# A change to a kernel

A Trainium2 kernel in raw Bass for eight cores. Each change is traced through the code before it is run; then its result is given, and at the end why.

## The inputs

The reference program's inputs, by name, type and shape, before any split over the cores:

~~~text
L0_attn_x: float32 [8, 512, 256]
L0_attn_norm_w: float32 [256]
L0_attn_norm_b: float32 [256]
L0_attn_in_w: float32 [256, 1024]
L0_attn_in_b: float32 [1024]
L0_attn_conv_w: float32 [512, 4]
L0_attn_conv_b: float32 [512]
L0_attn_bc_w: float32 [512, 32]
L0_attn_bc_b: float32 [32]
L0_attn_dtr_w: float32 [512, 16]
L0_attn_dtr_b: float32 [16]
L0_attn_dt_w: float32 [16, 512]
L0_attn_dt_b: float32 [512]
L0_attn_out_w: float32 [512, 256]
L0_attn_out_b: float32 [256]
L0_ffn_wqkv: float32 [2, 256, 1536]
L0_ffn_q_scale: float32 [2, 64]
L0_ffn_k_scale: float32 [2, 64]
L0_ffn_wo: float32 [2, 512, 256]
L0_ffn_ln_g: float32 [2, 256]
L0_ffn_ln_b: float32 [2, 256]
L0_ffn_w1: float32 [2, 256, 1364]
L0_ffn_b1: float32 [2, 1364]
L0_ffn_w2: float32 [2, 682, 256]
L0_ffn_b2: float32 [2, 256]
L1_attn_Wq: float32 [256, 1024]
L1_attn_Wk: float32 [256, 1024]
L1_attn_Wv: float32 [256, 1024]
L1_attn_Wf: float32 [256, 1024]
L1_attn_Wb: float32 [256, 16]
L1_attn_A_log: float32 [16]
L1_attn_dt_bias: float32 [1024]
L1_attn_Wg: float32 [256, 1024]
L1_attn_bg: float32 [1024]
L1_attn_Wo: float32 [1024, 256]
L1_attn_norm_w: float32 [64]
L1_ffn_W1: float32 [1024, 256]
L1_ffn_W2: float32 [256, 1024]
L1_ffn_ln_g: float32 [256]
L1_ffn_ln_b: float32 [256]
L1_ffn_router_W: float32 [128, 256]
L1_ffn_router_b: float32 [128]
L1_ffn_raw_U: float32 [128, 256]
L1_ffn_raw_V: float32 [128, 256]
L1_ffn_gamma: float32 [1, 1, 256]
~~~

## The kernel

This version passes the check below. Parts that the changes do not touch are left out, as marked.

~~~python
from contextlib import ExitStack
import numpy as np
import concourse.bass as bass
from concourse import mybir
F32 = mybir.dt.float32
BF16 = mybir.dt.bfloat16
ACT = mybir.ActivationFunctionType
ALU = mybir.AluOpType
AX = mybir.AxisListType.X
P = 128
CORES = 8
B, L, H = 1, 512, 256
NT = L // P
HC = H // P
LN_EPS = 1e-5
INNER, NS, CONV, DTR = 512, 16, 4, 16
IC = INNER // P
DEPTH, NH, DH, WIN = 2, 8, 64, 128
FI = NH * DH
FC = FI // P
HID = int(H * 4 * 2 / 3)
UC = -(-HID // P)
# ... lines 23 to 25 left out
LH, LD = 16, 64
# ... lines 27 to 31 left out
    half = np.arange(0, DH, 2, dtype=np.float32)
# ... lines 33 to 38 left out
    scale = base[None, :] ** power[:, None]
    scale = np.concatenate([scale, scale], -1)
    sign = np.where(np.arange(DH) < DH // 2, -1.0, 1.0).astype(np.float32)
    cos, sin = np.cos(freqs), np.sin(freqs) * sign
# ... lines 43 to 47 left out
    after = (i[None, :] > i[:, None]).astype(np.float32)
    gap = np.maximum(i[None, :] - 1 - i[:, None], 0)
    steps = np.broadcast_to(i[None, :], (P, P))
    tail = (P - 1 - i)[:, None]
# ... lines 52 to 62 left out
        self.banks, self.filled_sem, self.emptied_sem = banks, filled, emptied
        self.place, self.by, self.nth, count = {}, [], [], {}
        for i, (key, engine) in enumerate(products):
# ... lines 66 to 70 left out
    def bank(self, key):
        return self.banks[self.place[key] % len(self.banks)]
    def claim(self, pe, key):
        before = self.place[key] - len(self.banks)
        if before >= 0:
            pe.wait_ge(self.emptied_sem[self.by[before]], self.nth[before])
        return self.bank(key)
    def filled(self, eng, key):
        eng.wait_ge(self.filled_sem, self.place[key] + 1)
        return self.bank(key)
    def emptied(self, eng, key):
        i = self.place[key]
        eng.wait_ge(self.emptied_sem[self.by[i]], self.nth[i])
# ... lines 84 to 100 left out
        for before, after in zip(homes, homes[1:]):
# ... lines 102 to 113 left out
    def hold(self, func):
        if func in self.SETS and self.SETS[func] != self.now:
            self.now = self.SETS[func]
            self.nc.scalar.preload_act_table_set(self.now)
class Chain:
    def __init__(self, eng, sem):
        self.eng, self.sem, self.count = eng, sem, 0
    def __call__(self, instruction):
        self.count += 1
        instruction.then_inc(self.sem, 1)
        self.eng.wait_ge(self.sem, self.count)
def split3(ap, n):
    return ap.rearrange("p (a b) -> p a b", a=n)
def spread(column, shape):
# ... lines 128 to 134 stand in the diff
HIDDEN_BANKS = UC // 2
def behind(g):
    return ATT[g - 2] if g >= 2 else None
POINTS = [(0, 0, "D")] + [tile + (part,) for tile in ATT[1:] for part in "ABCD"] + [("tail", i) for i in range(3)]
# ... lines 139 to 144 stand in the diff
def block_products():
    def hidden(l, t):
        return [(("h", l, t, b), "dve") for b in range(HIDDEN_BANKS)]
# ... lines 148 to 150 left out
    for g, (l, t) in enumerate(ATT):
# ... lines 152 to 168 stand in the diff
    out += [(("xb", f), "act") for f in range(IC)] + [(("z", f), "act") for f in range(IC)]
    out += [(("dt", c), "dve") for c in range(IC)] + [(("mean",), "dve")]
    return out
def stage_one(nc, ctx, block, ps, mem, w, consts):
    def sb(name, shape, dt=F32):
        return mem.new("one_" + name, shape, dt)
    def sem(name):
        return ctx.enter_context(nc.semaphore("one_" + name))
    ident = sb("ident", [P, P])[:]
# ... lines 178 to 182 left out
    wo = [sb(f"wo{l}", [P, FC, H]) for l in range(DEPTH)]
    w1 = [sb(f"w1_{l}", [P, HC, 2 * HID]) for l in range(DEPTH)]
    w2 = [sb(f"w2_{l}", [P, UC, H]) for l in range(DEPTH)]
    out_w = sb("out_w", [P, IC, H])
# ... lines 187 to 201 left out
    xf = sb("xf", [P, NT, H])
    xs = sb("xs", [P, NT, H])
    hT = sb("hT", [P, HC * (L + 1)])
    hT_write = hT[:, :].rearrange("p (c t) -> p c t", c=HC)[:, :, 0:L]
    qk = sb("qk", [P, 2, FI])
# ... lines 207 to 213 left out
    pT = hid[:, 0:NH * 2 * P].rearrange("p (h k q) -> p h k q", h=NH, k=2)
    u = hid[:, NH * 2 * P:NH * 2 * P + UC * P].rearrange("p (f t) -> p f t", f=UC)
    nT = hid[:, NH * 2 * P + UC * P:].rearrange("p (c t) -> p c t", c=HC)
    rope_table = hid[:, 0:4 * NT * DH]
    window_table = hid[:, 4 * NT * DH:4 * NT * DH + 2 * P]
    sq = sb("scratch", [P, 2, L])
    oT = sb("oT", [P, FC, P])
# ... lines 221 to 227 left out
    rsum = sb("rsum", [P, PAIRS, 2])
    xb = sb("xb", [P, IC, L + CONV - 1])
# ... lines 230 to 237 left out
    st = sb("st", [P, 2 * SLOTS, L])
    zT = st[:, 0:HC, :]
    decay = ps[:, DECAY_BANK:DECAY_BANK + 2, :]
    bcr_w = sb("bcr_w", [P, IC, 64 + DTR])
    dt_w = sb("dt_w", [DTR, INNER])
    turned = sb("turned", [P, L])
# ... lines 244 to 249 stand in the diff
    rope_ready = sem("rope_ready")
    setup_chain = sem("setup_chain")
    FB = Banks(block_products(), [ps[:, i, :] for i in range(FFN_BANKS)], sem("blk_filled"),
# ... lines 253 to 263 stand in the diff
    rstd_ready = sem("rstd_ready")
    xn_ready = sem("xn_ready")
    zn_ready = sem("zn_ready")
    opening = {name: sem("opening_" + name) for name in ("var", "xn", "zn")}
    logs_ready = sem("logs_ready")
    sq_ready = sem("sq_ready")
# ... lines 270 to 277 stand in the diff
    rwide_ready = sem("rwide_ready")
# ... lines 279 to 292 left out
    scanned = sem("scanned")
# ... lines 294 to 299 stand in the diff
    def columns(name):
# ... lines 301 to 303 left out
    x_rows = w["L0_attn_x"].rearrange("b (t p) h -> b p t h", p=P)
# ... lines 305 to 316 left out
        for part in range(2):
# ... lines 318 to 341 left out
    def loads_done(eng, *groups):
        for group in groups:
            eng.wait_ge(loaded[group], 16 * len(loads[group]))
# ... lines 345 to 348 left out
    def rows_free(sp, point):
        j = HALF_AT.get(point)
        if j is not None and j % 2 and (j + 7) // 2 < NS:
            load_row(sp, (j + 7) // 2)
# ... lines 353 to 363 stand in the diff
            for group in ORDER:
                for dst, src in loads[group]:
                    sp.dma_start(dst, src).then_inc(loaded[group], 16)
            sp.wait_ge(memset_done, 1)
            for g, (l, t) in enumerate(ATT):
# ... lines 369 to 385 left out
                if g == 7:
                    FB.filled(sp, ("v", 1, NT - 1))
# ... lines 388 to 393 stand in the diff
                sp.dma_start(xs[:, t, 0:P], xf[:, t, 0:P]).then_inc(shifted[l][t], 16)
                sp.dma_start(xs[1:P, t, P:H], xf[0:P - 1, t, P:H]).then_inc(shifted[l][t], 16)
                before = xf[P - 1:P, t - 1, P:H] if t else zero_row
# ... lines 397 to 407 stand in the diff
        def mm(out, lhsT, rhs, first, last):
            return pe.matmul(out, lhsT, rhs, start=first, stop=last)
        def close(product, banks):
            product.then_inc(banks.filled_sem, 1)
# ... lines 412 to 423 left out
        def ssm_project(name, first_chunk, chunks=range(IC)):
# ... lines 425 to 448 left out
        def ssm_row(point):
            j = HALF_AT.get(point)
            if j is None or j % 2 == 0 and j or j == HALVES - 1:
                return
            n = (j + 1) // 2
            if n == 0:
                pe.wait_ge(c_split, 1)
            bank = CB.claim(pe, ("Crow", n))
            close(mm(bank, pick3[:, n:n + 1].to_broadcast([64 + NS, P]), bc3[:, 0, :], True, True), CB)
# ... lines 458 to 501 left out
        def turn_p(l, t, pairs):
            g = l * NT + t
            for p in pairs:
                bank = FB.claim(pe, ("pT", l, t, p)).rearrange("p (h k q) -> p h k q", h=2, k=2)
                FB.emptied(pe, ("s", l, t, p))
                for h in range(2):
                    for k in range(0 if t else 1, 2):
                        last = pe.transpose(bank[:, h, k, :], sm[:, p, h, k * P:(k + 1) * P], ident)
                close(last, FB)
        def turn_sums(l, t):
            bank = FB.claim(pe, ("rb", l, t))
            pe.wait_ge(rwide_ready, l * NT + t + 1)
            for j in range(FC):
                last = pe.transpose(bank[:, j * P:(j + 1) * P], rwide[:, j * P:(j + 1) * P], ident)
            close(last, FB)
# ... lines 517 to 529 left out
        def attend_out(l, t):
            bank = FB.claim(pe, ("wo", l, t))
            FB.emptied(pe, ("oT", l, t))
            if t == 0:
                loads_done(pe, f"wo{l}")
# ... lines 535 to 540 stand in the diff
        def ffn_hidden(l, t):
# ... lines 542 to 554 left out
        def ffn_down(l, t):
            bank = FB.claim(pe, ("down", l, t))
            for f in range(UC):
                m = P if f < UC - 1 else LAST + 1 + l
                if f % 2 == 0:
                    FB.emptied(pe, ("h", l, t, f // 2))
                last = mm(bank[:, 0:H], u[0:m, f, :], w2[l][0:m, f, :], f == 0, f == UC - 1)
            close(last, FB)
# ... lines 563 to 571 left out
        for g, (l, t) in enumerate(ATT):
            ahead = ATT[g + 1] if g + 1 < TILES else None
            if g == 0:
                ssm_rates()
# ... lines 576 to 618 stand in the diff
            tables.hold(func)
            return nc.scalar.activation(out, src, func, **kw)
        def free(instruction, banks):
            instruction.then_inc(banks.emptied_sem["act"], 1)
# ... lines 623 to 676 left out
        def inverse_deviation(l, t):
            norms[0] += 1
            inverse_root(rstd[:, t:t + 1], var[:, t:t + 1], var_ready, norms[0], rstd_ready)
# ... lines 680 to 689 left out
        def decays(point):
            j = HALF_AT.get(point)
            if j is None:
                return
            if j == 0:
                write_decays(0)
            if j + 1 < HALVES:
                write_decays(j + 1)
        def features(l, t):
            src = FB.filled(act, ("hT", l, t))[:, 0:HC * P]
            free(run(hT_write[:, :, t * P:(t + 1) * P], split3(src, HC), ACT.Copy), FB)
        def square(l, t, i):
# ... lines 702 to 708 stand in the diff
        def turned_qk(l, t):
            for key, dst in ((("qT", l, t), qT[:]), (("kT", l, t), kT[:, (l * NT + t) % 2])):
                free(run(dst, split3(FB.filled(act, key), PAIRS), ACT.Copy), FB)
        def attention(l, t):
# ... lines 713 to 723 left out
            def take(p):
                src = FB.filled(act, ("pT", l, t, p)).rearrange("p (h k q) -> p h k q", h=2, k=2)
                k = 0 if t else 1
                first, last = score_heads(p)
                free(run(pT[:, first:last + 1:2, k:2, :], src[:, :, k:2, :], ACT.Copy), FB)
            ahead = ATT[g + 1] if g + 1 < TILES else None
            if ahead and ahead[0]:
# ... lines 731 to 758 stand in the diff
            free(run(oT[:], split3(src, FC), ACT.Copy), FB)
            decays((l, t, "C"))
            if ahead:
                turned_qk(*ahead)
# ... lines 763 to 770 stand in the diff
                pairs = rsum[:, 2 * a:2 * a + 2, :].rearrange("p b i -> p i b")
                dst = rwide[:, 2 * a * P:2 * (a + 1) * P].rearrange("p (i b d) -> p i b d", i=2, b=2)
                last = run(dst, pairs.unsqueeze(3).to_broadcast([P, 2, 2, DH]), ACT.Copy)
            last.then_inc(rwide_ready, 1)
        def stage_two_norms():
            later.loads_done(act, "queries", "setup")
            run(later.squares, later.ubasis[:], ACT.Square, accum_out=later.unit[:, 0:1]).then_inc(later.prep["squares"], 1)
# ... lines 778 to 794 stand in the diff
            src = FB.filled(act, ("nT", l, t))
            for c in range(HC):
                at = l * HC + c
                last = run(nT[:, c, :], src[:, c * P:(c + 1) * P], ACT.Identity,
                           scale=cols["ln_g"][:, at:at + 1], bias=cols["ln_b"][:, at:at + 1])
# ... lines 800 to 824 left out
        tables.hold(ACT.Exp)
# ... lines 826 to 838 stand in the diff
        norms = [0]
        def tt(out, a, b, op):
            return nc.vector.tensor_tensor(out, a, b, op)
        def norm_statistics(src, tiles, step, ready):
# ... lines 843 to 850 left out
        def norm_rows(src, dst, tiles, signal):
            for t in tiles:
                nc.vector.tensor_scalar(dst[:, t, :], src[:, t, :], mv[:, t, 0:1], rstd[:, t:t + 1],
                                        ALU.subtract, ALU.mult).then_inc(signal, 1)
# ... lines 855 to 905 left out
        def weigh_states(point):
# ... lines 907 to 909 left out
            n, half = divmod(j, 2)
            slot = 2 * (j % SLOTS)
            crow = CB.filled(dve, ("Crow", n)).unsqueeze(1).to_broadcast([P, 2, L])
            dve.wait_ge(scanned, n * IC + 2 * half + 2)
# ... lines 914 to 923 stand in the diff
            dve.wait_ge(sq_ready, 2 * g + i + 1)
            if g:
                FB.filled(dve, (name + "T",) + ATT[g - 1])
            if t == 0:
# ... lines 928 to 941 stand in the diff
                .then_inc(sums_ready, 1)
        def least_squares(l, t):
            dve.wait_ge(sums_ready, 2 * (l * NT + t) + 2)
            nc.vector.tensor_scalar(ssq[:], ssq[:], 1e-24, None, ALU.max).then_inc(ssq_ready, 1)
        def attention(l, t):
            g = l * NT + t
            lo = 0 if t else P
            ahead = ATT[g + 1] if g + 1 < TILES else None
            for p in range(PAIRS):
# ... lines 951 to 993 stand in the diff
            tt(oT[:], src, oT[:], ALU.mult).then_inc(FB.emptied_sem["dve"], 1)
        def stage_two_rates():
            dve.wait_ge(later.prep["rate_exp"], 1)
            nc.vector.tensor_scalar(later.rate[:], later.rate[:], -1.0, -1e30, ALU.mult, ALU.max)\
                .then_inc(later.prep["rates"], 1)
            dve.wait_ge(later.prep["squares"], 2)
            dve.memset(later.neghalf[:], -0.5)
            nc.vector.tensor_scalar(later.unit[:, 2:4], later.unit[:, 0:2], UNIT_EPS * UNIT_EPS, None, ALU.max)\
                .then_inc(later.prep["unit_max"], 1)
        def stage_two_biases():
            later.loads_done(dve, "setup")
            dve.memset(later.one[:], 1.0)
            dve.memset(later.tiny[:], 1e-5)
            nc.vector.tensor_scalar(later.dtb[:], later.dtb[:], -1.0, None, ALU.mult).then_inc(later.prep["biases"], 1)
        def add_rows(key, t):
            if key == ("wo", 0, 0):
                dve.wait_ge(xf_ready, 1)
            tt(xf[:, t, :], xf[:, t, :], FB.filled(dve, key)[:, 0:H], ALU.add)\
                .then_inc(FB.emptied_sem["dve"], 1)
        def norm_starts(l, t):
            dve.wait_ge(shifted[l][t], 16 * 3)
            norm_statistics(xs, [t], chain, var_ready)
# ... lines 1016 to 1034 left out
        for part in range(2):
# ... lines 1036 to 1049 left out
        nc.vector.tensor_copy(ident_bf[:], ident)
        last_tap_bias()
# ... lines 1052 to 1085 stand in the diff
            loads_done(pool, "rope")
            table = rope_table.rearrange("p (k t d) -> p k t d", k=4, t=NT)
# ... lines 1088 to 1095 left out
                                                       split3(table[:, 2 * i + 1, t], 2), flip, ALU.mult)
                last.then_inc(rope_ready, 1)
# ... lines 1098 to 1103 stand in the diff
            nc.gpsimd.tensor_tensor(rows, rows, factors, ALU.mult).then_inc(qk_ready, 1)
        def inputs(j):
            n, half = divmod(j, 2)
# ... lines 1107 to 1110 left out
            row = brow[:, n % 2, :].unsqueeze(1).to_broadcast([P, 2, L])
# ... lines 1112 to 1126 left out
        def rows(point):
# ... lines 1128 to 1131 left out
                for i in range(SLOTS):
                    inputs(i)
# ... lines 1134 to 1139 stand in the diff
        scale_qk(0, 0)
        for g, (l, t) in enumerate(ATT):
            if g + 1 < TILES:
# ... lines 1143 to 1165 stand in the diff
FIRST_CONST = CONST_AT["after"][0]
def score_quad(j):
    return [2 * (QUAD * (j // 2) + i) + j % 2 for i in range(QUAD)]
STATE_AFTER = {2: 0, 5: 1}
def mixer_products():
    def pairs(name, t, engine):
        return [((name, t, i), engine) for i in range(2)]
    def scores(t):
# ... lines 1174 to 1180 stand in the diff
        out += pairs("v", t, "act")
# ... lines 1182 to 1195 left out
def stage_two_state(nc, ctx, mem, w, consts):
# ... lines 1197 to 1200 left out
    def sem(name):
        return ctx.enter_context(nc.semaphore("two_" + name))
# ... lines 1203 to 1205 left out
    s.vt, s.rb = over(["w2_0"], ("vt", [P, KD]), ("rb", [P, NB]))
    s.neghalf, s.wb, s.rate, s.col, s.unit, s.decay_k, s.decay_all, s.one, s.tiny, s.dtb, s.bgc = over(
        ["w2_0"], ("neghalf", [P, NT]), ("wb", [P, HC, LH]), ("rate", [P, LH + LH // 2]), ("col", [P, 2 * HC + 1]),
        ("unit", [P, 4]), ("decay_k", [P, LH]), ("decay_all", [P, LH // 2]), ("one", [P, 1]), ("tiny", [P, 1]),
        ("dtb", [P, KC]), ("bgc", [P, KC]))
    s.decay_s, = over(["in_w"], ("decay_s", [P, LH, P]))
# ... lines 1212 to 1219 left out
    s.wo, = over(["vv", "qT"], ("wo", [P, KC, H]))
# ... lines 1221 to 1224 left out
    s.xn, = over(["xs"], ("xn", [P, NT, H]))
    s.zn, = over(["hT"], ("zn", [P, NT, H]))
    s.xT, = over(["brow"], ("xT", [P, HC, L]))
    s.nT, = over(["qk"], ("nT", [P, HC, L]))
# ... lines 1229 to 1240 left out
    s.og, s.oT = over(["two_wg"], ("og", [P, KC, P]), ("oT", [P, KC, P]))
# ... lines 1242 to 1263 left out
    for half in range(2):
        part = slice(half * LD, (half + 1) * LD)
# ... lines 1266 to 1269 left out
    s.prep = {step: sem("prep_" + step) for step in ("squares", "rate_exp", "rates", "unit_max", "unit_roots", "decays",
                                                     "decays_masked", "biases", "basis", "wo")}
    def loads_done(eng, *groups):
        for group in groups:
            eng.wait_ge(s.loaded[group], 16 * len(s.loads[group]))
    def const(name):
        a, n = CONST_AT[name]
        return s.cst[:, a - FIRST_CONST:a - FIRST_CONST + n]
    s.loads_done, s.const = loads_done, const
    return s
def stage_two(nc, ctx, block, ps, before, s, result):
    ident, xi, tables = before.ident, before.xf, before.tables
    wq, wk, wf, wg, wb, wo, w1t, w2t, router = s.wq, s.wk, s.wf, s.wg, s.wb, s.wo, s.w1t, s.w2t, s.router
    wv = [s.wv0, s.wv1]
    ubasis, uT, vbasis, rb, one, tiny, neghalf, col = s.ubasis, s.uT, s.vbasis, s.rb, s.one, s.tiny, s.neghalf, s.col
    decay_s, decay_q, decay_k, decay_all = s.decay_s, s.decay_q, s.decay_k, s.decay_all
    xn, zn, xT, nT, qT, big, beta, r = s.xn, s.zn, s.xT, s.nT, s.qT, s.big, s.beta, s.r
    top, mass, k, v, vt, sqs, kn, kT, qd, sm = s.top, s.mass, s.k, s.v, s.vt, s.sqs, s.kn, s.kT, s.qd, s.sm
    og, ogg, osq, state, oT, stat, mv, var, rstd = s.og, s.ogg, s.osq, s.state, s.oT, s.stat, s.mv, s.var, s.rstd
    loads_done, const = s.loads_done, s.const
# ... lines 1290 to 1295 left out
    def sem(name):
        return ctx.enter_context(nc.semaphore("two_" + name))
    BK = Banks(mixer_products(), before.banks, sem("filled"),
# ... lines 1299 to 1303 left out
    xn_ready = sem("xn_ready")
    zn_ready = sem("zn_ready")
# ... lines 1306 to 1335 left out
    def _(pe):
        def mm(out, lhsT, rhs, first, last):
            return pe.matmul(out, lhsT, rhs, start=first, stop=last)
        def close(product):
            product.then_inc(BK.filled_sem, 1)
# ... lines 1341 to 1448 left out
        def turn_rows(t):
            pe.wait_ge(xn_ready, t + 1)
            turn(("xT", t), lambda c: xn[:, t, c * P:(c + 1) * P], HC)
        def key_rows(t):
# ... lines 1453 to 1466 stand in the diff
        pe.wait_ge(s.prep["basis"], 1)
        turn(("uT",), lambda c: ubasis[:, c * P:(c + 1) * P], HC)
        pe.wait_ge(zn_ready, NT)
# ... lines 1470 to 1510 left out
    def _(act):
        def run(out, src, func, **kw):
            tables.hold(func)
            return nc.scalar.activation(out, src, func, **kw)
        def take(dst, key, func, **kw):
            src = BK.filled(act, key)
            if len(dst.shape) == 3:
                src = src[:, 0:dst.shape[1] * dst.shape[2]].rearrange("p (a b) -> p a b", a=dst.shape[1])
            run(dst, src, func, **kw).then_inc(BK.emptied_sem["act"], 1)
# ... lines 1520 to 1522 left out
        def rows_turned(t):
            take(xT[:, :, t * P:(t + 1) * P], ("xT", t), ACT.Copy)
# ... lines 1525 to 1535 left out
        def output_roots(t):
# ... lines 1537 to 1542 left out
            for i in range(2):
                bank = BK.bank(("ss", t, i))
                act.wait_ge(oln_ready, 2 * t + i + 1)
                run(bank, bank, ACT.Exp, scale=-0.5).then_inc(oroot_ready, 1)
        rows_turned(0)
# ... lines 1548 to 1555 stand in the diff
        for c in range(HC):
# ... lines 1557 to 1562 left out
        run(alpha, alpha, ACT.Ln, bias=one[:]).then_inc(alpha_ready, 1)
# ... lines 1564 to 1588 left out
    def _(dve):
        chain = Chain(dve, dve_chain)
        def tt(out, a, b, op):
# ... lines 1592 to 1598 stand in the diff
            chain(last)
            for t in tiles:
# ... lines 1601 to 1606 stand in the diff
                                        ALU.subtract, ALU.mult).then_inc(signal, 1)
        def route():
            chain(tt(r[:], split3(BK.filled(dve, ("r",)), NT), rb[:].unsqueeze(1).to_broadcast([P, NT, NB]), ALU.add))
            nc.vector.tensor_scalar(r[:], r[:], -TAU, TAU, ALU.max, ALU.min).then_inc(BK.emptied_sem["dve"], 1)
# ... lines 1611 to 1651 left out
        def state_step(t):
# ... lines 1653 to 1655 left out
            for i in range(2):
                bank = split3(BK.filled(dve, ("u", t, i)), 4)
                for half in range(2):
                    part = slice(half * LD, (half + 1) * LD)
                    dst, src = state[part, t, 4 * i:4 * i + 4, :], bank[part, :, half * LD:(half + 1) * LD]
                    if t:
                        ins = tt(dst, dst, src, ALU.add)
                    else:
                        ins = nc.vector.tensor_copy(dst, src)
# ... lines 1665 to 1678 stand in the diff
        loads_done(dve, "values_gates", "setup")
        nc.vector.tensor_scalar(wo[:], wo[:], col[:, 2 * HC:2 * HC + 1], None, ALU.mult).then_inc(s.prep["wo"], 1)
# ... lines 1681 to 1722 left out
        def tt(out, a, b, op):
            return nc.gpsimd.tensor_tensor(out, a, b, op)
# ... lines 1725 to 1767 left out
        ps = ctx.enter_context(nc.psum_tensor("ps", [P, 8, 512], F32))
        block = ctx.enter_context(nc.Block())
        first, later = stage_one(nc, ctx, block, ps, mem, aps, aps["shape_constants"])
        stage_two(nc, ctx, block, ps, first, later, result)
def kernel(**inputs):
# ... lines 1773 to 1776 left out
    def given(name, value):
        a = np.ascontiguousarray(value)
        arrays[f"in_{name}"] = a
        aps[name] = nc.dram_tensor(f"in_{name}", a.shape, mybir.dt.from_np(a.dtype), kind="ExternalInput").ap()
# ... lines 1781 to 1794 left out
~~~

## The check

Each version is built for the chip and then run in the instruction-level simulator with its race detector on. The run must end, and the outputs must be finite and agree with the reference within bounds. A version can fail by a data race, a semaphore race, a deadlock, NaN or inf, wrong values, a read of memory that it has not written, or a refusal by the build. The simulator fills memory that was never written with NaN and refuses most reads of bytes that still belong to an earlier tile.

## Change 1, to the kernel above

~~~diff
--- before.py
+++ after.py
@@ -128,7 +128,6 @@
     return column.unsqueeze(2).to_broadcast(shape)
 FFN_BANKS = 4
 DECAY_BANK = 6
-POOL_GATES = 2
 ATT = [(l, t) for l in range(DEPTH) for t in range(NT)]
 TILES = DEPTH * NT
 PAIRS = FC
@@ -139,6 +138,7 @@
 HALF_AT = {point: j for j, point in enumerate(POINTS)}
 HALVES = 2 * NS
 SLOTS = 4
+LAST_SLOT = [2 * ((HALVES - 2 + half) % SLOTS) for half in range(2)]
 assert len(POINTS) == HALVES
 def score_heads(p):
     return [4 * (p // 2) + 2 * i + p % 2 for i in range(2)]
@@ -152,17 +152,18 @@
         ahead = ATT[g + 1] if g + 1 < TILES else None
         out += [(("hT",) + ahead, "act")] if ahead and ahead[0] else []
         out += [(("s", l, t, p), "act") for p in range(PAIRS)]
-        out += [(("pT", l, t, 0), "act")] + ([(("q",) + ahead, "dve")] if ahead else [])
-        out += [(("pT", l, t, 1), "act")] + ([(("k",) + ahead, "dve"), (("v",) + ahead, "act")] if ahead else [])
+        out += [(("q",) + ahead, "dve")] if ahead else []
+        out += [(("pT", l, t, p), "act") for p in range(2)]
+        out += [(("v",) + ahead, "act")] if ahead else []
         out += [(("pT", l, t, p), "act") for p in range(2, PAIRS)]
+        out += [(("k",) + ahead, "dve")] if ahead else []
         out += hidden(*behind(g)) if behind(g) else []
-        out += [(("oT", l, t), "dve"), (("rb", l, t), "act")]
+        out += [(("rb", l, t), "act"), (("oT", l, t), "dve")]
         out += [(("down",) + behind(g), "dve")] if behind(g) else []
         out += [(("qT",) + ahead, "act"), (("kT",) + ahead, "act")] if ahead else []
+        out += [(("nT",) + ATT[g - 1], "act")] if g else []
         out += [(("wo", l, t), "dve")]
-        out += [(("nT",) + ATT[g - 1], "act")] if g else []
-    out += hidden(1, 2) + [(("nT", 1, 3), "act"), (("down", 1, 2), "dve")] + hidden(1, 3) + [(("down", 1, 3), "dve")]
-    out += [(("ssm", t), "dve") for t in range(NT)]
+    out += hidden(1, 2) + [(("down", 1, 2), "dve"), (("nT", 1, 3), "act")] + hidden(1, 3) + [(("out", 1), "dve"), (("down", 1, 3), "dve")]
     return out
 def ssm_products():
     out = [(("zT", c), "act") for c in range(HC)]
@@ -244,6 +245,7 @@
     left = hid[0:NS, NH * 2 * P:NH * 2 * P + L]
     rwide = turned
     later = stage_two_state(nc, ctx, mem, w, consts)
+    later_steps = {}
     tables = Tables(nc)
     memset_done = sem("memset_done")
     masks_ready = sem("masks_ready")
@@ -253,11 +255,11 @@
                {"act": sem("blk_act_emptied"), "dve": sem("blk_dve_emptied")})
     MB = Banks(ssm_products(), [ps[:, i, :] for i in range(FFN_BANKS, 8)], sem("ssm_filled"),
                {"act": sem("ssm_act_emptied"), "dve": sem("ssm_dve_emptied")})
-    CB = Banks([(("Crow", n), "dve") for n in range(NS)], [ps[:, i, :] for i in range(FFN_BANKS, DECAY_BANK)],
+    CB = Banks([(("Crow", n), "dve") for n in range(NS)] + [(("out", 0), "dve")], [ps[:, i, :] for i in range(FFN_BANKS, DECAY_BANK)],
                sem("row_filled"), {"dve": sem("row_emptied")})
     xf_ready = sem("xf_ready")
     shifted = [[sem(f"shifted_{l}_{t}") for t in range(NT)] for l in range(DEPTH)]
-    x_again = sem("x_again")
+    x_again = [sem(f"x_again_{i}") for i in range(3)]
     x_added = sem("x_added")
     dve_chain = sem("dve_chain")
     var_ready = sem("var_ready")
@@ -270,8 +272,7 @@
     ssq_ready = sem("ssq_ready")
     rnorm_ready = sem("rnorm_ready")
     qk_ready = sem("qk_ready")
-    sin_ready = sem("sin_ready")
-    cos_ready = sem("cos_ready")
+    rotated = sem("rotated")
     sums_ready = sem("sums_ready")
     smax_ready = sem("smax_ready")
     rinv_ready = sem("rinv_ready")
@@ -294,6 +295,10 @@
     hc_ready = sem("hc_ready")
     y_added = sem("y_added")
     gated_ready = sem("gated_ready")
+    turned_row = sem("turned_row")
+    last_row = sem("last_row")
+    out_done = sem("out_done")
+    xi_ready = sem("xi_ready")
     def const(name):
         a, n = CONST_AT[name]
         return consts[:, a:a + n]
@@ -353,11 +358,8 @@
     def load_next(sp, group):
         for dst, src in later.loads[group]:
             sp.dma_start(dst, src).then_inc(later.loaded[group], 16)
-    def ssm_out(pe, t):
-        bank = FB.claim(pe, ("ssm", t))
-        for c in range(IC):
-            last = pe.matmul(bank[:, 0:H], y[:, c, t * P:(t + 1) * P], out_w[:, c, :], start=c == 0, stop=c == IC - 1)
-        last.then_inc(FB.filled_sem, 1)
+    def out_bank(t):
+        return (FB.bank(("out", 1)) if t // 2 else CB.bank(("out", 0)))[:, t % 2 * H:(t % 2 + 1) * H]
     @block.sync
     def _(sp):
         with nc.allow_non_contiguous_dma(reason="per-feature vectors as columns, once"):
@@ -388,6 +390,7 @@
                     load_next(sp, "keys")
                     FB.emptied(sp, ("k", 1, NT - 1))
                     load_next(sp, "decay_gates")
+                    sp.dma_start(xs[:, 0:2], x_rows[0][:, 0:2]).then_inc(x_again[0], 16)
                 for part in "ABC":
                     rows_free(sp, (l, t, part))
                 FB.emptied(sp, ("wo", l, t))
@@ -397,11 +400,10 @@
                 sp.dma_start(xs[0:1, t, P:H], before).then_inc(shifted[l][t], 16)
                 rows_free(sp, (l, t, "D"))
             load_next(sp, "values_gates")
-            FB.filled(sp, ("nT", 1, NT - 2))
-            sp.dma_start(xs[:, 0:NT - 1], x_rows[0][:, 0:NT - 1]).then_inc(x_again, 16)
-            FB.filled(sp, ("nT", 1, NT - 1))
-            sp.dma_start(xs[:, NT - 1], x_rows[0][:, NT - 1]).then_inc(x_again, 16)
-            FB.filled(sp, ("down", 1, NT - 1))
+            for i in range(2):
+                FB.filled(sp, ("nT", 1, NT - 2 + i))
+                sp.dma_start(xs[:, NT - 2 + i], x_rows[0][:, NT - 2 + i]).then_inc(x_again[1 + i], 16)
+            FB.filled(sp, ("h", 1, NT - 1, HIDDEN_BANKS - 1))
             load_next(sp, "down")
     @block.tensor
     def _(pe):
@@ -535,6 +537,14 @@
             for c in range(FC):
                 last = mm(bank[:, 0:H], oT[:, c, :], wo[l][:, c, :], c == 0, c == FC - 1)
             close(last, FB)
+        def ssm_out(t, chunks):
+            for c in chunks:
+                mm(out_bank(t), y[:, c, t * P:(t + 1) * P], out_w[:, c, :], c == 0 and t % 2 == 0, False)
+        def last_row_out(t, half):
+            for c in range(2):
+                last = mm(out_bank(t), st[:, LAST_SLOT[half] + c, t * P:(t + 1) * P], out_w[:, 2 * half + c, :], False,
+                          (half, c) == (1, 1) and t % 2 == 1)
+            return last
         def ffn_in(l, t):
             pe.wait_ge(n_ready, l * NT + t + 1)
             turn(FB, ("nT", l, t), lambda c: xs[:, t, c * P:(c + 1) * P], HC)
@@ -576,43 +586,56 @@
             if ahead and ahead[0]:
                 features(*ahead)
             scores(l, t)
-            ssm_row((l, t, "A"))
-            turn_p(l, t, [0])
             if ahead:
                 project(*ahead, "q")
-            turn_p(l, t, [1])
+            turn_p(l, t, range(2))
+            ssm_row((l, t, "A"))
             if ahead:
-                project(*ahead, "kv")
+                project(*ahead, "v")
             turn_p(l, t, range(2, PAIRS))
+            if ahead:
+                project(*ahead, "k")
             if g == 0:
                 ssm_mean()
             if behind(g):
                 ffn_hidden(*behind(g))
+            ssm_row((l, t, "C"))
+            turn_sums(l, t)
             attend(l, t)
-            ssm_row((l, t, "B"))
-            turn_sums(l, t)
             if behind(g):
                 ffn_down(*behind(g))
-            ssm_row((l, t, "C"))
             if ahead:
                 turn_qk(*ahead)
-            attend_out(l, t)
             if g:
                 ffn_in(*ATT[g - 1])
+            attend_out(l, t)
             ssm_row((l, t, "D"))
         ffn_hidden(1, 2)
-        ffn_in(1, 3)
         ssm_row(("tail", 0))
         ffn_down(1, 2)
+        ffn_in(1, 3)
+        loads_done(pe, "ssm_out")
+        CB.claim(pe, ("out", 0))
+        pe.wait_ge(gated_ready, 1)
+        for t in range(2):
+            ssm_out(t, range(2))
         ffn_hidden(1, 3)
-        ssm_row(("tail", 1))
-        ssm_row(("tail", 1))
-        ssm_row(("tail", 2))
-        ffn_down(1, 3)
-        loads_done(pe, "ssm_out")
-        pe.wait_ge(gated_ready, IC)
-        for t in range(NT - 2):
-            ssm_out(pe, t)
+        FB.claim(pe, ("out", 1))
+        for t in range(2, NT):
+            ssm_out(t, range(2))
+        pe.wait_ge(gated_ready, 2)
+        for t in range(NT):
+            ssm_out(t, range(2, IC))
+        pe.wait_ge(last_row, 1)
+        for t in range(NT):
+            last_row_out(t, 0)
+        pe.wait_ge(last_row, 2)
+        for t in range(NT):
+            last = last_row_out(t, 1)
+            if t == 1:
+                last.then_inc(out_done, 1)
+        close(last, FB)
+        later_steps["down"] = lambda: ffn_down(1, 3)
     @block.scalar
     def _(act):
         def run(out, src, func, **kw):
@@ -702,7 +725,7 @@
             g = l * NT + t
             bank = FB.filled(act, ("qk"[i], l, t))
             if g:
-                act.wait_ge(ssq_ready, g)
+                act.wait_ge(rotated, g)
             run(sq[:, i, :], bank, ACT.Square).then_inc(sq_ready, 1)
         def values(l, t):
             free(run(vv[:, (l * NT + t) % 3, :], FB.filled(act, ("v", l, t)), ACT.Copy), FB)
@@ -731,28 +754,28 @@
                 features(*ahead)
             for p in range(PAIRS):
                 exps(p)
-            take(0)
             if ahead:
                 square(*ahead, 0)
+            take(0)
+            take(1)
             if g == 0:
                 rates()
+            if ahead:
+                values(*ahead)
             decays((l, t, "A"))
+            take(2)
+            if g:
+                inverse_deviation(*ATT[g - 1])
             if ahead:
                 square(*ahead, 1)
-            take(1)
-            if ahead:
-                values(*ahead)
-            take(2)
             take(3)
+            widen_sums(g)
             decays((l, t, "B"))
             if behind(g):
                 ffn_gates(*behind(g))
             tables.hold(ACT.Exp)
-            widen_sums(g)
             if ahead:
                 inverse_norms(g + 1)
-            if g:
-                inverse_deviation(*ATT[g - 1])
             src = FB.filled(act, ("rb", l, t))
             if g:
                 FB.filled(act, ("wo",) + ATT[g - 1])
@@ -763,8 +786,6 @@
             if g:
                 ffn_features(*ATT[g - 1])
             decays((l, t, "D"))
-            if g == 6:
-                stage_two_norms()
         def widen_sums(g):
             act.wait_ge(rinv_ready, g + 1)
             for a in range(2):
@@ -778,17 +799,17 @@
             act.wait_ge(later.prep["squares"], 1)
             run(later.squares, later.vbasis[:], ACT.Square, accum_out=later.unit[:, 1:2]).then_inc(later.prep["squares"], 1)
             run(later.rate[:], later.rate[:], ACT.Exp).then_inc(later.prep["rate_exp"], 1)
-        def stage_two_decays():
+        def stage_two_decays(heads):
             act.wait_ge(later.prep["rates"], 1)
+            for h in heads:
+                last = run(later.decay_s[:, h, :], later.const("gap"), ACT.Exp, scale=later.rate[:, h:h + 1])
+            last.then_inc(later.prep["decays"], 1)
+        def stage_two_steps():
             rate = later.rate
-            for h in range(LH):
-                if h == LH - UC:
-                    FB.emptied(act, ("h", 1, 3, HIDDEN_BANKS - 1))
-                run(later.decay_s[:, h, :], later.const("gap"), ACT.Exp, scale=rate[:, h:h + 1])
             for j in range(LH // 2):
                 run(later.decay_q[:, j, :], later.const("steps"), ACT.Exp, scale=rate[:, LH + j:LH + j + 1])
             run(later.decay_k[:], rate[:, 0:LH], ACT.Exp, scale=later.const("tail"))
-            run(later.decay_all[:], rate[:, LH:], ACT.Exp, scale=float(P)).then_inc(later.prep["decays"], 1)
+            run(later.decay_all[:], rate[:, LH:], ACT.Exp, scale=float(P))
         def ffn_features(l, t):
             if t == 0:
                 loads_done(act, f"ffn{l}")
@@ -826,13 +847,19 @@
         turned_qk(0, 0)
         for l, t in ATT:
             attention(l, t)
+        stage_two_norms()
         ffn_gates(1, 2)
+        tables.hold(ACT.Exp)
+        decays(("tail", 0))
         inverse_deviation(1, 3)
         ffn_features(1, 3)
-        for i in range(3):
-            decays(("tail", i))
+        decays(("tail", 1))
+        stage_two_decays(range(LH - UC))
         ffn_gates(1, 3)
-        stage_two_decays()
+        tables.hold(ACT.Exp)
+        stage_two_steps()
+        FB.emptied(act, ("h", 1, NT - 1, HIDDEN_BANKS - 1))
+        stage_two_decays(range(LH - UC, LH))
     @block.vector
     def _(dve):
         chain = Chain(dve, dve_chain)
@@ -914,10 +941,20 @@
             dst = st[:, slot:slot + 2, :] if n else y[:, 2 * half:2 * half + 2, :]
             ins = tt(dst, st[:, slot:slot + 2, :], crow, ALU.mult)
             ins.then_inc(CB.emptied_sem["dve"] if half else hc_ready, 1)
-        def half_row(point):
-            scans(point)
-            weigh_states(point)
-        def rotate(l, t, i):
+        def last_row_gates(half):
+            rows = xb[:, 2 * half:2 * half + 2, CONV - 1:]
+            for c in range(2):
+                MB.emptied(dve, ("z", 2 * half + c))
+            if half:
+                dve.wait_ge(last_row, 1)
+            row = CB.filled(dve, ("Crow", NS - 1)).unsqueeze(1).to_broadcast([P, 2, L])
+            tt(sq[:], rows, row, ALU.mult).then_inc(turned_row, 1)
+        def weigh_last(half):
+            dve.wait_ge(turned_row, half + 1)
+            dve.wait_ge(scanned, (NS - 1) * IC + 2 * half + 2)
+            states = st[:, LAST_SLOT[half]:LAST_SLOT[half] + 2, :]
+            tt(states, states, sq[:], ALU.mult).then_inc(last_row, 1)
+        def rotate_sin(l, t, i):
             g = l * NT + t
             name = "qk"[i]
             bank = FB.filled(dve, (name, l, t))
@@ -928,14 +965,16 @@
                 dve.wait_ge(rope_ready, l + 1)
             swapped = bank.rearrange("p (h s d) -> p h s d", h=NH, s=2)[:, :, ::-1, :]
             sin = split3(rope[:, l, 2 * i + 1, t, :], 2).unsqueeze(1).to_broadcast([P, NH, 2, DH // 2])
-            tt(qk[:, i, :].rearrange("p (h s d) -> p h s d", h=NH, s=2), swapped, sin, ALU.mult)\
-                .then_inc(sin_ready, 1)
-            heads = bank.rearrange("p (h d) -> p h d", h=NH)
+            tt(qk[:, i, :].rearrange("p (h s d) -> p h s d", h=NH, s=2), swapped, sin, ALU.mult)
+        def rotate_cos(l, t, i):
+            heads = FB.bank(("qk"[i], l, t)).rearrange("p (h d) -> p h d", h=NH)
             cos = rope[:, l, 2 * i, t, :].unsqueeze(1).to_broadcast([P, NH, DH])
-            dve.wait_ge(sin_ready, 2 * g + i + 1)
-            tt(heads, heads, cos, ALU.mult).then_inc(cos_ready, 1)
-            dve.wait_ge(cos_ready, 2 * g + i + 1)
-            tt(qk[:, i, :], qk[:, i, :], bank, ALU.add).then_inc(FB.emptied_sem["dve"], 1)
+            dve.wait_ge(sums_ready, 2 * (l * NT + t) + i + 1)
+            tt(sq[:, i, :].rearrange("p (h d) -> p h d", h=NH), heads, cos, ALU.mult).then_inc(FB.emptied_sem["dve"], 1)
+        def rotate(l, t, i):
+            rotate_sin(l, t, i)
+            square_sums(l, t, i)
+            rotate_cos(l, t, i)
         def square_sums(l, t, i):
             dve.wait_ge(sq_ready, 2 * (l * NT + t) + i + 1)
             nc.vector.reduce_sum(ssq[:, i, :], sq[:, i, :].rearrange("p (h d) -> p h d", h=NH), AX)\
@@ -951,43 +990,38 @@
                 bank = split3(FB.filled(dve, ("s", l, t, p)), 2)
                 nc.vector.tensor_reduce(nmax[:, p, :], bank[:, :, lo:], AX, ALU.max, negate=True)\
                     .then_inc(smax_ready, 1)
+            scans((l, t, "A"))
             if g == 0:
                 rate_inputs()
-            half_row((l, t, "A"))
+            FB.emptied(dve, ("s", l, t, PAIRS - 1))
+            nc.vector.reciprocal(rsum[:], rsum[:]).then_inc(rinv_ready, 1)
             if ahead:
                 rotate(*ahead, 0)
+            weigh_states((l, t, "A"))
+            if g:
+                norm_starts(*ATT[g - 1])
             if g == 0:
                 clip_rates()
+            scans((l, t, "B"))
             if ahead:
                 rotate(*ahead, 1)
-            scans((l, t, "B"))
-            if ahead:
-                square_sums(*ahead, 0)
-            weigh_states((l, t, "B"))
-            FB.emptied(dve, ("s", l, t, PAIRS - 1))
-            nc.vector.reciprocal(rsum[:], rsum[:]).then_inc(rinv_ready, 1)
-            if g:
-                norm_starts(*ATT[g - 1])
-            if ahead:
-                square_sums(*ahead, 1)
                 least_squares(*ahead)
+            scans((l, t, "C"))
             if behind(g):
                 for b in range(HIDDEN_BANKS):
                     hidden(*behind(g), b)
             if g == 0:
                 split_rows()
-            scans((l, t, "C"))
-            normalize_out(l, t)
             if g:
                 norm_ends(*ATT[g - 1])
+            weigh_states((l, t, "B"))
+            normalize_out(l, t)
+            weigh_states((l, t, "C"))
             if behind(g):
                 add_rows(("down",) + behind(g), behind(g)[1])
-            weigh_states((l, t, "C"))
             scans((l, t, "D"))
             add_rows(("wo", l, t), t)
             weigh_states((l, t, "D"))
-            if g == 6:
-                stage_two_rates()
         def normalize_out(l, t):
             src = split3(FB.filled(dve, ("oT", l, t)), FC)
             FB.emptied(dve, ("rb", l, t))
@@ -1052,34 +1086,28 @@
         convolve()
         for i in range(2):
             rotate(0, 0, i)
-            square_sums(0, 0, i)
         least_squares(0, 0)
         loads_done(dve, "window")
         nc.vector.tensor_copy(window[:], window_table).then_inc(masks_ready, 1)
         for l, t in ATT:
             attention(l, t)
-        norm_starts(1, 3)
+        scans(("tail", 0))
+        weigh_states(("tail", 0))
+        last_row_gates(0)
         for b in range(HIDDEN_BANKS):
             hidden(1, 2, b)
+        norm_starts(1, 3)
+        stage_two_rates()
         norm_ends(1, 3)
-        half_row(("tail", 0))
+        scans(("tail", 1))
+        weigh_last(0)
         add_rows(("down", 1, 2), 2)
-        half_row(("tail", 1))
-        half_row(("tail", 2))
-        for b in range(HIDDEN_BANKS):
-            hidden(1, 3, b)
-        dve.wait_ge(x_again, 32)
-        FB.emptied(dve, ("down", 1, 2))
-        tt(xf[:, 0:NT - 1], xf[:, 0:NT - 1], xs[:, 0:NT - 1], ALU.add).then_inc(x_added, 1)
-        dve.wait_ge(y_added, HALVES - 2)
-        for c in range(POOL_GATES, IC):
-            MB.emptied(dve, ("z", c))
-            tt(y[:, c, :], y[:, c, :], xb[:, c, CONV - 1:], ALU.mult).then_inc(gated_ready, 1)
-        add_rows(("down", 1, 3), 3)
-        FB.emptied(dve, ("down", 1, 3))
-        tt(xf[:, NT - 1], xf[:, NT - 1], xs[:, NT - 1], ALU.add).then_inc(x_added, 1)
-        dve.wait_ge(x_added, 2)
-        stage_two_biases()
+        last_row_gates(1)
+        scans(("tail", 2))
+        weigh_last(1)
+        later_steps["hidden"] = lambda: [hidden(1, NT - 1, b) for b in range(HIDDEN_BANKS)]
+        later_steps["down_added"] = lambda: add_rows(("down", 1, NT - 1), NT - 1)
+        later_steps["biases"] = stage_two_biases
     @block.gpsimd
     def _(pool):
         def rope_rows():
@@ -1098,6 +1126,8 @@
         def scale_qk(l, t):
             g = l * NT + t
             FB.emptied(pool, ("k", l, t))
+            nc.gpsimd.tensor_tensor(qk[:], qk[:], sq[:], ALU.add).then_inc(rotated, 1)
+            pool.wait_ge(rotated, g + 1)
             pool.wait_ge(rnorm_ready, g + 1)
             rows = qk[:].rearrange("p i (h d) -> p (i h) d", h=NH)
             factors = spread(rnorm[:].rearrange("p i h -> p (i h)"), [P, 2 * NH, DH])
@@ -1134,6 +1164,16 @@
             sums(j)
             if j + SLOTS < HALVES:
                 inputs(j + SLOTS)
+        def gates(half):
+            pool.wait_ge(y_added, HALVES - 5 + half)
+            part = slice(2 * half, 2 * half + 2)
+            for c in range(2):
+                MB.emptied(pool, ("z", 2 * half + c))
+            nc.gpsimd.tensor_tensor(y[:, part, :], y[:, part, :], xb[:, part, CONV - 1:], ALU.mult).then_inc(gated_ready, 1)
+        def add_x(i, tiles, key):
+            pool.wait_ge(x_again[i], 16)
+            FB.emptied(pool, key)
+            nc.gpsimd.tensor_tensor(xf[:, tiles], xf[:, tiles], xs[:, tiles], ALU.add).then_inc(x_added, 1)
         pool.wait_ge(opening["xn"], NT)
         nc.gpsimd.tensor_copy(xf[:], xs[:]).then_inc(xf_ready, 1)
         rope_rows()
@@ -1143,23 +1183,31 @@
                 scale_qk(*ATT[g + 1])
             for part in "ABCD":
                 rows((l, t, part))
-        for i in range(3):
-            rows(("tail", i))
-        pool.wait_ge(y_added, HALVES - 2)
-        for c in range(POOL_GATES):
-            MB.emptied(pool, ("z", c))
-            nc.gpsimd.tensor_tensor(y[:, c, :], y[:, c, :], xb[:, c, CONV - 1:], ALU.mult).then_inc(gated_ready, 1)
+        gates(0)
+        add_x(0, slice(0, 2), ("down", 1, 1))
+        rows(("tail", 0))
+        gates(1)
+        add_x(1, slice(2, 3), ("down", 1, 2))
+        add_x(2, slice(3, 4), ("wo", 1, 3))
         pool.wait_ge(later.prep["unit_max"], 1)
         nc.gpsimd.tensor_tensor(later.unit[:, 0:2], later.unit[:, 2:4], later.neghalf[:, 0:2], ALU.pow)\
             .then_inc(later.prep["unit_roots"], 1)
     def add_last(dve, t):
-        key = ("ssm", t)
-        nc.vector.tensor_tensor(xf[:, t, :], xf[:, t, :], FB.filled(dve, key)[:, 0:H], ALU.add)\
-            .then_inc(FB.emptied_sem["dve"], 1)
-        FB.emptied(dve, key)
+        if t < 2:
+            dve.wait_ge(out_done, 1)
+        else:
+            FB.filled(dve, ("out", 1))
+        dve.wait_ge(x_added, max(t, 1))
+        if t == NT - 1:
+            later_steps["down_added"]()
+            FB.emptied(dve, ("down", 1, 3))
+        nc.vector.tensor_tensor(xf[:, t, :], xf[:, t, :], out_bank(t), ALU.add).then_inc(xi_ready, 1)
+        dve.wait_ge(xi_ready, t + 1)
     before = Tensors()
-    before.banks = [ps[:, i, :] for i in range(FFN_BANKS, 8)] + [FB.bank(("ssm", t)) for t in range(NT)]
-    before.ident, before.xf, before.add_last, before.ssm_out, before.tables = ident, xf, add_last, ssm_out, tables
+    before.banks = [CB.bank(("Crow", NS - 1)), decay[:, 0, :], decay[:, 1, :], FB.bank(("h", 1, NT - 1, 2)),
+                    FB.bank(("h", 1, NT - 1, 1)), CB.bank(("out", 0)), FB.bank(("down", 1, NT - 1)), FB.bank(("out", 1))]
+    before.ident, before.xf, before.add_last, before.tables = ident, xf, add_last, tables
+    before.last_hidden, before.last_down, before.biases = later_steps["hidden"], later_steps["down"], later_steps["biases"]
     return before, later
 QUAD = 4
 HALF = KD // 2
@@ -1174,7 +1222,7 @@
         return [(("s", t, j), "dve") for j in range(LH // QUAD)]
     out = [(("xT", 0), "act"), (("xT", 1), "act")]
     for t in range(NT):
-        out += pairs("k", t, "act") + ([(("xT", t + 2), "act")] if t + 2 < NT else [])
+        out += pairs("k", t, "act") + ([(("xT", 2), "act"), (("xT", 3), "act")] if t == 0 else [])
     out += [(("q", f), "act") for f in range(KC)] + [(("uT",), "act")] + [(("nT", c), "act") for c in range(HC)]
     out += [(("r",), "dve")]
     for t in range(NT):
@@ -1453,14 +1501,14 @@
             BK.emptied(pe, ("xT", t))
             token_rows("k", t, [wk[:, c] for c in range(HC)])
         loads_done(pe, "keys")
-        before.ssm_out(pe, NT - 2)
         turn_rows(0)
-        before.ssm_out(pe, NT - 1)
+        before.last_down()
         turn_rows(1)
         for t in range(NT):
             key_rows(t)
-            if t + 2 < NT:
-                turn_rows(t + 2)
+            if t == 0:
+                turn_rows(2)
+                turn_rows(3)
         loads_done(pe, "queries")
         for f in range(KC):
             column("q", wq, xT, f)
@@ -1548,8 +1596,9 @@
         rows_turned(1)
         for t in range(NT):
             token_rows("k", k, t)
-            if t + 2 < NT:
-                rows_turned(t + 2)
+            if t == 0:
+                rows_turned(2)
+                rows_turned(3)
         for f in range(KC):
             take(qT[:, f, :], ("q", f), ACT.Silu)
         take(uT[:], ("uT",), ACT.Copy)
@@ -1592,7 +1641,7 @@
             return nc.vector.tensor_tensor(out, a, b, op)
         def by_head(ap):
             return ap.rearrange("p (h d) -> p h d", d=LD)
-        def norm(src, dst, tiles, count, signal):
+        def norm_statistics(src, tiles):
             cut = slice(tiles[0], tiles[-1] + 1)
             for t in tiles:
                 last = nc.vector.bn_stats(stat[:, t, :], src[:, t, :])
@@ -1601,6 +1650,7 @@
                 last = nc.vector.bn_aggr(mv[:, t, :], stat[:, t, :])
             chain(last)
             nc.vector.tensor_scalar(var[:, cut], mv[:, cut, 1], LN_EPS, None, ALU.add).then_inc(var_ready, 1)
+        def norm_rows(src, dst, tiles, count, signal):
             dve.wait_ge(rstd_ready, count)
             for t in tiles:
                 nc.vector.tensor_scalar(dst[:, t, :], src[:, t, :], mv[:, t, 0:1], rstd[:, t:t + 1],
@@ -1665,14 +1715,19 @@
                 ins.then_inc(BK.emptied_sem["dve"], 1)
         for t in range(NT):
             before.add_last(dve, t)
-            norm(xi, xn, [t], t + 1, xn_ready)
+            norm_statistics(xi, [t])
+            if t == 0:
+                before.last_hidden()
+            norm_rows(xi, xn, [t], t + 1, xn_ready)
         dve.wait_ge(xn_ready, NT)
-        norm(xn, zn, range(NT), NT + 1, zn_ready)
+        norm_statistics(xn, range(NT))
+        before.biases()
+        norm_rows(xn, zn, range(NT), NT + 1, zn_ready)
         dve.wait_ge(s.prep["unit_roots"], 1)
         nc.vector.scalar_tensor_tensor(out=vbasis[:], in0=vbasis[:], scalar=s.unit[:, 1:2], in1=s.gamma[:],
                                        op0=ALU.mult, op1=ALU.mult)
         nc.vector.tensor_scalar(ubasis[:], ubasis[:], s.unit[:, 0:1], None, ALU.mult).then_inc(s.prep["basis"], 1)
-        dve.wait_ge(s.prep["decays"], 1)
+        dve.wait_ge(s.prep["decays"], 2)
         tt(decay_s[:], decay_s[:], const("after").unsqueeze(1).to_broadcast([P, LH, P]), ALU.mult)\
             .then_inc(s.prep["decays_masked"], 1)
         dve.wait_ge(s.prep["decays_masked"], 1)
~~~

### Trace

1. The hunks in diff order.
 - Constants: `POOL_GATES` goes; `LAST_SLOT` = 2*((30+half)%4) = 4 and 6.
 - `block_products`: FB order changes, the `ssm` products go, and `("out", 1)` on "dve" comes before `("down", 1, 3)`.
 - CB gains `("out", 0)`; `x_again` becomes three semaphores; `rotated`, `turned_row`, `last_row`, `out_done`, `xi_ready` are new.
 - SP: xs[:, 0:2] is reloaded at g == 7, tiles 2 and 3 later, and "down" is loaded after the last h bank is filled.
 - PE: new order, and the output product is split into `ssm_out` and `last_row_out`.
 - ACT: order changes, and the decays are split in two (`prep["decays"]` reaches 2).
 - DVE: new `rotate`, `last_row_gates` and `weigh_last`; a new tail; three deferred steps.
 - Pool: the sin/cos sum, `gates`, `add_x`.
 - `add_last` and `before.banks` are rewritten; stage two gets a new xT order and a split norm.

2. FB order against PE issue order. For a tile with behind and with ahead in layer 1, the list is hT, s0..s3, q, pT0, pT1, v, pT2, pT3, k, h0..h2, rb, oT, down, qT, kT, nT, wo. PE runs features, scores, q, turn_p(0,1), v, turn_p(2,3), k, ffn_hidden, turn_sums, attend, ffn_down, turn_qk, ffn_in, attend_out. These agree. In the tail the list is h×3, down(1,2), nT(1,3), h×3, out1, down(1,3), and PE issues the same, with down(1,3) deferred to `last_down`. This closes.

3. Do the claims four places back form a cycle? pT2 claims q's bank, which `rotate_cos` empties after `square(*ahead, 0)`; ACT runs that before take(0). rb claims k's bank, which `rotate(*ahead, 1)` empties and which needs `square(*ahead, 1)`. ACT reaches that after `inverse_deviation`, whose `var_ready` DVE raises before rotate 1. wo claims down's bank, and DVE runs `add_rows(("down",) ...)` before the wo add. No cycle appears.

4. The rotation. `rotate_sin` writes qk; `rotate_cos` waits `sums_ready` 2g+i+1 before overwriting sq[:, i]. Pool waits k emptied, adds sq into qk, raises `rotated`, and waits g+1 before scaling. ACT's next `square` waits `rotated` ≥ g, so sq is not overwritten under Pool. PSUM is read once by DVE after ACT's read (`sq_ready`). This closes.

5. Crow and CB. POINTS gives A j = 4g-3, C j = 4g-1, tail0 j = 29. `ssm_row` acts at j = 0 and odd j up to 29, so n runs 0 to 15, and the dropped B and tail calls did nothing. `("out", 0)` has place 16, so it claims against Crow 14, which `weigh_states(("tail", 0))` (j = 29, half 1) empties. This closes.

6. Output accumulation. Token tiles 0 and 1 share a bank; only t even, c == 0 starts. The Trainium skill (PSUM page) says a first matmul clears written-bits over the whole bank, and a later one without the flag overwrites where the bit is clear. Tile 1's first product therefore overwrites columns 256 to 511. The groups are legal.

7. The last state row. `gates(0)` waits `y_added` 27, reached by sums(28); `gates(1)` waits 28, after sums(29). DVE computes sq = gate * Crow 15, then st slots 4 and 6 times sq, with `turned_row` and `last_row` between. PE waits `last_row` 1 and 2. The arithmetic is complete.

8. xs reload at g == 7. Could it overwrite rows PE still transposes for nT(1,1)? SP has already passed `FB.emptied(sp, ("wo", l, t))` for (1,2). PE now issues `ffn_in(1,1)` before `attend_out(1,2)`, and matmuls finish in program order. Closed. `add_x` waits `x_again` and the relevant emptied count, and `add_last` waits `x_added` 1, 1, 2, 3.

9. Emptied counts on FB's DVE semaphore. `emptied` waits `self.emptied_sem[self.by[i]]` for `self.nth[i]`, a per-engine ordinal; the lines filling `nth` are left out, but the `count` dict and its use in `claim` fix the meaning: the product's number among those of its engine. Who increments for `("out", 1)`, declared "dve"? The old `add_last` ended with `.then_inc(FB.emptied_sem["dve"], 1)` for every `ssm` product. The new one ends with `.then_inc(xi_ready, 1)`, and no other printed line empties out1.

10. Does anything wait past that ordinal? Let h(1,3,2) be number K. Then out1 is K+1 and down(1,3) is K+2. After `last_hidden` the semaphore stands at K. In `add_last(3)`, `later_steps["down_added"]()` calls `add_rows`, which increments once, giving K+1. The next line is `FB.emptied(dve, ("down", 1, 3))`, which waits for K+2. All earlier DVE products raise one each: `rotate_cos` replaces the old third rotate instruction's increment, while `normalize_out` and `add_rows` keep theirs. `hidden` is left out and unchanged. A spare increment there would already make earlier exact waits, such as `ffn_down`'s on h, pass early. Could a later instruction supply the missing one? Any on DVE's queue sits behind the blocked wait, and no other engine raises this semaphore. The wait is unsatisfiable.

11. Does execution reach that point? `add_last(0)` has `out_done` and `x_added` 1; `last_hidden` has ACT's `ffn_gates(1,3)`; `turn_rows(0)` gets `xn_ready` 1. `last_down` claims h(1,3,0)'s bank, emptied at K-2, and waits only to K. Tiles 1 and 2 pass. At t = 3 DVE stops, so `xn_ready` never reaches 4 and PE stalls in `turn_rows(3)`. For CB, `("out", 0)` is also never emptied, but no wait asks for it.

12. Remaining places. `before.banks` is eight distinct banks: 5, 6, 7, h2's, h1's, 4, down's and out1's. h2 and h1 are reused only after `last_down` waited for them. The destinations of "down" and the place of `later.squares` are left out, so a race there is possible but not shown. `stage_two_biases` merely moves before the zn rows.

13. Weighing. The orders, slots and accumulation hold where printed. The certain fault, on every schedule, is the FB emptied semaphore ending at K+1 while DVE waits for K+2 in `add_last(3)`. Unseen overlays could race sooner but nothing printed establishes it. The forecast is a hang at DVE's wait for down(1,3).

Verdict before the run: it deadlocks (chance of passing: 4 in 100).

### Result

The version deadlocked.

~~~text
DeadlockException: Deadlock detected!
simulate(): machine quiescent with 59 timeline(s) still parked — deadlock:
  core 0 I-3483: parked on SemWait { wait: SyncWait { sync_type: semaphore, id: 199, ant_name: Some("two_dve_emptied"), wait_mode: sem_ge_imm, wait_value: Some(31), wait_reg: None }, receive_overhead_ns: 0 }
  core 0 I-3519: parked on SemWait { wait: SyncWait { sync_type: semaphore, id: 204, ant_name: Some("two_xn_ready"), wait_mode: sem_ge_imm, wait_value: Some(4), wait_reg: None }, receive_overhead_ns: 29 }
  core 0 I-4156: parked on SemWait { wait: SyncWait { sync_type: semaphore, id: 197, ant_name: Some("two_filled"), wait_mode: sem_ge_imm, wait_value: Some(6), wait_reg: None }, receive_overhead_ns: 8 }
[cut]
~~~

## Trying a fix

Steps 9 to 11 found it. In the message, PE in `turn_rows(3)` lacks `two_xn_ready` 4, and ACT lacks `two_filled` 6, `("xT", 3)`. DVE's own line is likely cut. Releasing `("out", 1)` first supplies K+1; Crow 15 and `("out", 0)` have no printed waiter.

~~~diff
--- before.py
+++ after.py
@@ -1199,9 +1199,13 @@
             FB.filled(dve, ("out", 1))
         dve.wait_ge(x_added, max(t, 1))
+        added = nc.vector.tensor_tensor(xf[:, t, :], xf[:, t, :], out_bank(t), ALU.add)
         if t == NT - 1:
+            added.then_inc(FB.emptied_sem["dve"], 1)
+            FB.emptied(dve, ("out", 1))
             later_steps["down_added"]()
             FB.emptied(dve, ("down", 1, 3))
-        nc.vector.tensor_tensor(xf[:, t, :], xf[:, t, :], out_bank(t), ALU.add).then_inc(xi_ready, 1)
-        dve.wait_ge(xi_ready, t + 1)
+        else:
+            added.then_inc(xi_ready, 1)
+            dve.wait_ge(xi_ready, t + 1)
     before = Tensors()
     before.banks = [CB.bank(("Crow", NS - 1)), decay[:, 0, :], decay[:, 1, :], FB.bank(("h", 1, NT - 1, 2)),
~~~

At t = 3 the output add raises K+1 and the down add K+2, so both exact waits can be met and the second add reads a finished row. `xi_ready` is waited only to 3. Two fp32 additions change order, which the bounds should allow. The main risk is a race or a missing count in the rest of stage two, which the hang kept from running. Chance of passing: 80 in 100.

The patched version passed the check.

The pass confirms that with the output add's release DVE gets past its wait for down(1, 3), and that the new order of the two additions stays within bounds; it was not run on a chip. This cures the fault. Given up is the down add's place ahead of tile 3's output add. `last_row_gates(1)` and the tile 1 add could likewise raise `CB.emptied_sem["dve"]`, though no printed line waits for either.

## Why change 1 failed

The rule comes from `emptied`, which waits for a product's ordinal among those of its engine: a declared product needs its increment wherever something waits for it or for a later product of that engine. Before the change `add_last` gave each `ssm` product its increment and waited for it. A chip would be expected to hang as well, since the Trainium skill's hang page lists unsatisfiable semaphore waits as a cause (not run).

The trace in hindsight. The forecast was right. Step 10 decided it, with K+1 reached against K+2 awaited, and step 11 foretold the stall in `turn_rows(3)`.

Step 4 is false in "PSUM is read once by DVE": `rotate_sin` reads the bank through `swapped` and `rotate_cos` reads it again through `heads`, so twice. Its closing stands, because only the second read signals emptied.

Steps 9 and 10 took the meaning of `nth` and the body of `hidden` from left-out lines, and step 7 took the `y_added` totals from them. The failure and the patched version's pass bear out the first two. The possible overlay race of step 12 did not show in the patched version.

To carry over. When a change adds a product to an ordinal-counted bank list, or rewrites its last reader, check that the reader still raises that list's emptied semaphore before any wait on that product or on a later product of the same engine.
